# A change to a kernel

A Trainium2 kernel in raw Bass for eight cores. Each change is traced through the code before it is run; then its result is given, and at the end why.

## The inputs

The reference program's inputs, by name, type and shape, before any split over the cores:

~~~text
L0_attn_x: float32 [4, 4096, 1024]
L0_attn_wq: float32 [1024, 1024]
L0_attn_wk: float32 [256, 1024]
L0_attn_wv: float32 [256, 1024]
L0_attn_wo: float32 [1024, 1024]
L0_attn_q_norm_w: float32 [64]
L0_attn_k_norm_w: float32 [64]
L0_ffn_W_r: float32 [1024, 1024]
L0_ffn_W_k: float32 [1024, 1024]
L0_ffn_W_v: float32 [1024, 1024]
L0_ffn_mu_r: float32 [1024]
L0_ffn_mu_k: float32 [1024]
~~~

## The kernel

This version passes the check below. Parts that the changes do not touch are left out, as marked.

~~~python
import numpy as np
import concourse.bass as bass
import concourse.mybir as mybir
from concourse.bass_utils import run_bass_kernel_spmd
F32 = mybir.dt.float32
AF = mybir.ActivationFunctionType
ALU = mybir.AluOpType
D = 1024
NCH = 8
NH = 16
HD = 64
B, L = 4, 4096
CORE_T = 2048
HALO = 16
TILE = 512
NT = CORE_T // TILE
TT = TILE + HALO
BLOCKS = [(0, 112), (112, 112), (224, 112), (336, 112), (448, 64)]
NB = len(BLOCKS)
NSTEP = 2 * NB
NU = 11
NLOAD = 22
NEG = -1e30
SHIFT = 8.0
# ... lines 25 to 47 left out
KQ, QM, QL, F0, F1, R0, R1, O0, O1, W0, W1 = range(NU)
XN, XK, XR, AT, KA = range(5)
PROD = [XN, XN, XN, XK, XK, XR, XR, AT, AT, KA, KA]
LOADS = [[0, 1], [2, 3], [4], [6, 7], [8, 9], [10, 11], [12, 13], [14, 15], [16, 17], [18, 19], [20, 21]]
VLOAD = 5
def build_program():
    nc = bass.Bass("TRN2", target_bir_lowering=False, dynamic_dma_scratch_size=1024)
    xin = nc.dram_tensor("xin", [128, NCH * (CORE_T + HALO)], F32, kind="ExternalInput").ap()
    yout = nc.dram_tensor("yout", [D, CORE_T], F32, kind="ExternalOutput").ap()
    w_all = nc.dram_tensor("w_all", [NLOAD * 128, 2048], F32, kind="ExternalInput").ap()
    c_mask = nc.dram_tensor("c_mask", [128, 1792], F32, kind="ExternalInput").ap()
    c_blk = nc.dram_tensor("c_blk", [128, 128], F32, kind="ExternalInput").ap()
    c_selq = nc.dram_tensor("c_selq", [128, 64], F32, kind="ExternalInput").ap()
    c_selqt = nc.dram_tensor("c_selqt", [128, 256], F32, kind="ExternalInput").ap()
    c_vec = nc.dram_tensor("c_vec", [128, 32], F32, kind="ExternalInput").ap()
    sb = lambda name, shape: nc.alloc_sbuf_tensor(name, shape, F32).ap()
    pm = lambda name, shape: nc.alloc_psum_tensor(name, shape, F32).ap()
    xn = sb("xn", [128, NCH * TT])
    xry = sb("xry", [128, NCH * TILE])
    xkr = sb("xkr", [128, NCH * TILE])
    kact = sb("kact", [128, NCH * TILE])
    qbuf = sb("qbuf", [128, NCH * TILE])
    tbufs = [sb("tbuf0", [128, 4096]), sb("tbuf1", [128, 4096])]
    wslots = [sb("wslot0", [128, 3584]), sb("wslot1", [128, 3584]),
              sb("wslot2", [128, 3584]), sb("wslot3", [128, 3584])]
    u2bufs = [sb("u2buf0", [128, 512]), sb("u2buf1", [128, 512])]
    p5bufs = [sb("p5buf0", [128, 512]), sb("p5buf1", [128, 512])]
    kbuf = sb("kbuf", [128, 2 * TT])
# ... lines 76 to 90 left out
    vec = sb("vec", [128, 32])
    onesd = sb("onesd", [128, 128])
    ones32 = sb("ones32", [128, 32])
    psS = pm("psS", [128, 1024])
    psN = pm("psN", [128, 512])
    psO = pm("psO", [128, 512])
    psD = [pm("psD0", [128, 512]), pm("psD1", [128, 512]), pm("psD2", [128, 512]), pm("psD3", [128, 512])]
    SCALE, EPS_LN, EPS_RMS, ZERO, FIRST = (vec[:, i:i + 1] for i in range(5))
    QNW, KNW = vec[:, 5:6], vec[:, 6:7]
    MUR = [vec[:, 8 + i:9 + i] for i in range(NCH)]
    MUK = [vec[:, 16 + i:17 + i] for i in range(NCH)]
    v3 = lambda ap, n: ap.rearrange("p (c t) -> p c t", t=n)
    ch = lambda buf, ci: buf[:, TILE * ci: TILE * ci + TILE]
    xnc = lambda ci, lo, n: xn[:, TT * ci + lo: TT * ci + lo + n]
    xn3, xry3, xkr3, kact3, qbuf3 = v3(xn, TT), v3(xry, TILE), v3(xkr, TILE), v3(kact, TILE), v3(qbuf, TILE)
    kbuf3, ct3, mask4 = v3(kbuf, TT), v3(pbuf, TILE), v3(mask, 448)
    RAW = {XN: xn3[:, :, HALO:TT], XK: xkr3, XR: xry3, AT: qbuf3, KA: kact3}
    def tparts(tt, prod):
        t4 = tbufs[(5 * tt + prod) % 2].rearrange("p (k c t) -> p k c t", k=4, c=4)
        t3 = t4[:, 2] if prod == XN else RAW[prod][:, 0:4, 256:512]
        return t4[:, 0], t4[:, 1], t3, t4[:, 3]
    sqparts = [kact, tbufs[1]]
    def quarter(j, row, col):
        tok = slice(256 * col, 256 * col + 256)
        if j == KQ:
            ktok = slice(HALO + 256 * col, HALO + 256 * col + 256)
            return [(0, 256, kbuf3[:, row:row + 1, ktok]), (256, 512, qbuf3[:, 4 * row:4 * row + 1, tok])]
        if j == QM:
            return [(0, 512, qbuf3[:, 4 * row + 1:4 * row + 3, tok])]
        if j == QL:
            return [(0, 256, qbuf3[:, 4 * row + 3:4 * row + 4, tok])]
        if j in (F0, F1):
            return [(0, 512, kact3[:, 4 * row + 2 * (j - F0):4 * row + 2 * (j - F0) + 2, tok])]
        if j in (R0, R1):
            return [(0, 512, xkr3[:, 4 * row + 2 * (j - R0):4 * row + 2 * (j - R0) + 2, tok])]
        return [(0, 512, ct3[:, 2 * row:2 * row + 2, tok])]
    width = lambda j: 256 * len(LOADS[j])
    sem = lambda name: nc.semaphore(name).__enter__()
    s_const, s_vec, s_init, s_x = sem("const"), sem("vec"), sem("init"), sem("x")
    s_x0 = [[sem("x0h%dc%d" % (h, i)) for i in range(4)] for h in range(2)]
    s_wa, s_sumx0, s_sumx1 = sem("wa"), sem("sumx0"), sem("sumx1")
    s_w = [sem("w0"), sem("w1"), sem("w2"), sem("w3")]
    s_s12, s_s34 = sem("s12"), sem("s34")
    s_free = [sem("free%d" % i) for i in range(4)]
    s_p1, s_p6, s_p2, s_p7, s_p4, s_p3 = (sem(n) for n in ("p1", "p6", "p2", "p7", "p4", "p3"))
    s_p1c, s_p5, s_p5c = sem("p1c"), sem("p5"), sem("p5c")
    s_u2, s_c22, s_c11, s_c21 = sem("u2"), sem("c22"), sem("c11"), sem("c21")
    s_t = sem("tparts")
    s_xsq, s_sums, s_stat = sem("xsq"), sem("sums"), sem("stat")
    s_msq, s_var, s_std, s_xn = sem("msq"), sem("var"), sem("std"), sem("xn")
    s_lnsq, s_lnadd = sem("lnsq"), sem("lnadd")
    s_ksq, s_kss, s_kstd, s_kn = sem("ksq"), sem("kss"), sem("kstd"), sem("kn")
    s_bhd, s_kh, s_khsq, s_khss, s_khstd = sem("bhd"), sem("kh"), sem("khsq"), sem("khss"), sem("khstd")
    s_qsq, s_qss, s_qstd, s_qrec = sem("qsq"), sem("qss"), sem("qstd"), sem("qrec")
    s_bc, s_bco, s_qn = sem("bc"), sem("bco"), sem("qn")
    s_vmm, s_v, s_halo, s_xk, s_xr = sem("vmm"), sem("v"), sem("halo"), sem("xk"), sem("xr")
    s_ncopy, s_den, s_rec = sem("ncopy"), sem("den"), sem("rec")
    s_s, s_mask, s_exp, s_pv, s_att = sem("s"), sem("mask"), sem("exp"), sem("pv"), sem("att")
    s_kact, s_r = sem("kact"), sem("r")
    s_xres, s_post, s_y, s_tail = sem("xres"), sem("post"), sem("y"), sem("tail")
    PARTS = [(0, HALO + 256), (HALO + 256, 256)]
    PART_PS = [(psS[:, 0:HALO + 256], psS[:, 512:768 + HALO]), (psN[:, 0:256], psO[:, 0:256])]
    order = []
    for tt in range(NT):
        for j in range(NU):
            order += [("G1", tt, j), ("G2", tt, j), ("G3", tt, j)]
            if j == QL:
                order += [("V", tt, g) for g in range(5)] + [("BC", tt, c) for c in (0, 2, 4, 6)]
    BANK = {job: (i % 4, i // 4) for i, job in enumerate(order)}
    def sync_program(e):
        def load_w(tt, pos):
            n = NLOAD * tt + pos
            dst = wslots[n % 4][:, 0:2048]
            e.dma_start(out=dst, in_=w_all[128 * pos:128 * pos + 128, :]).then_inc(s_w[n % 4], 16)
        def x_piece(lo, n):
            return xin[:, NCH * lo:NCH * lo + NCH * n].rearrange("p (c t) -> p c t", t=n)
        def x_tile(tt):
            return x_piece(HALO + TILE * tt, TILE)
        yout3 = yout.rearrange("(c p) t -> p c t", p=128)
        for h, (lo, n) in enumerate(PARTS):
            for i in range(4):
                e.dma_start(out=xn3[:, 2 * i:2 * i + 2, lo:lo + n],
                            in_=x_piece(lo, n)[:, 2 * i:2 * i + 2, :]).then_inc(s_x0[h][i], 16)
            if h == 0:
                e.dma_start(out=vec[:, :], in_=c_vec[:, :]).then_inc(s_vec, 16)
        for n in range(2):
            e.dma_start(out=wslots[n][:, 0:1024], in_=w_all[128 * n:128 * n + 128, 0:1024]).then_inc(s_wa, 16)
        for n in range(2):
            e.dma_start(out=wslots[n][:, 1024:2048], in_=w_all[128 * n:128 * n + 128, 1024:2048]).then_inc(s_w[n], 16)
        e.dma_start(out=blk[:, :], in_=c_blk[:, :]).then_inc(s_const, 16)
        e.dma_start(out=selq[:, :], in_=c_selq[:, :]).then_inc(s_const, 16)
        e.dma_start(out=selqt[:, :], in_=c_selqt[:, :]).then_inc(s_const, 16)
        load_w(0, 2)
        load_w(0, 3)
        e.dma_start(out=mask[:, :], in_=c_mask[:, :]).then_inc(s_const, 16)
        for tt in range(NT):
            u = NU * tt
            e.wait_ge(s_p3, u + KQ + 1)
            if tt == 0:
                e.wait_ge(s_kh, 1)
            load_w(tt, 4)
            load_w(tt, 5)
            e.wait_ge(s_p3, u + QM + 1)
            load_w(tt, 6)
# ... lines 195 to 202 left out
            if tt + 1 < NT:
                e.wait_ge(s_halo, tt + 1)
                e.dma_start(out=xn3[:, :, HALO:TT], in_=x_tile(tt + 1)).then_inc(s_x, 16)
            e.wait_ge(s_p3, u + F1 + 1)
            load_w(tt, 12)
# ... lines 208 to 214 left out
            if tt == 0:
                for (lo, n), skip in zip(PARTS, (HALO, 0)):
                    e.dma_start(out=xry3[:, :, lo + skip - HALO:lo + n - HALO],
                                in_=x_piece(lo, n)[:, :, skip:n]).then_inc(s_xres, 8 * 2)
            else:
                e.dma_start(out=xry3, in_=x_tile(tt)).then_inc(s_xres, 16)
# ... lines 221 to 247 left out
    def tensor_program(e):
        def bank(job):
            b, n = BANK[job]
            if n > 0:
                e.wait_ge(s_free[b], n)
            return psD[b]
        def product(tt, j, group, quad, rhs, first):
            ps = psD[BANK[group, tt, j][0]]
            for i, pos in enumerate(LOADS[j]):
                slot = wslots[(NLOAD * tt + pos) % 4]
                for c in range(4):
                    mm = e.matmul(ps[:, 256 * i:256 * i + 256],
                                  slot[:, 512 * quad + 128 * c:512 * quad + 128 * c + 128], rhs[:, c, :],
                                  start=(first and i == 0 and c == 0), stop=(c == 3), skip_group_check=True)
            return mm
        def front(tt, j):
            prod = PROD[j]
            bank(("G1", tt, j))
            if tt == 0 and j == KQ:
                e.wait_ge(s_wa, 32)
            else:
                for pos in LOADS[j]:
                    n = NLOAD * tt + pos
                    e.wait_ge(s_w[n % 4], 16 * (n // 4 + 1))
            if j == KQ:
                e.wait_ge(s_xn, 2 * tt + 1)
            elif j == F0:
                e.wait_ge(s_xk, tt + 1)
            elif j == R0:
                e.wait_ge(s_xr, tt + 1)
            elif j == O0:
                e.wait_ge(s_att, NB * tt + NB)
            elif j == W0:
                e.wait_ge(s_kact, 4 * tt + 4)
            product(tt, j, "G1", QA11, RAW[prod][:, 0:4, 0:256], True).then_inc(s_p1, 1)
        def weighed(tt, j):
            return (NLOAD - 1) * tt + LOADS[j][-1] + (1 if j <= QL else 0)
        def p5(tt, j):
            bank(("G3", tt, j))
            e.wait_ge(s_s12, weighed(tt, j))
            e.wait_ge(s_t, 4 * (5 * tt + PROD[j]) + 1)
            product(tt, j, "G3", QS1, tparts(tt, PROD[j])[0], True).then_inc(s_p5, 1)
        def p6(tt, j):
            e.wait_ge(s_p1c, NU * tt + j + 1)
            e.wait_ge(s_t, 4 * (5 * tt + PROD[j]) + 2)
            product(tt, j, "G2", QS2, tparts(tt, PROD[j])[1], False).then_inc(s_p6, 1)
        def p2(tt, j):
            if j == KQ:
                e.wait_ge(s_xn, 2 * tt + 2)
            e.wait_ge(s_p1c, NU * tt + j + 1)
            product(tt, j, "G1", QA12, RAW[PROD[j]][:, 4:8, 0:256], False).then_inc(s_p2, 1)
        def p7(tt, j):
            e.wait_ge(s_u2, NU * tt + j + 1)
            e.wait_ge(s_t, 4 * (5 * tt + PROD[j]) + 3)
            e.wait_ge(s_s34, weighed(tt, j))
            product(tt, j, "G2", QS3, tparts(tt, PROD[j])[2], False).then_inc(s_p7, 1)
        def p4(tt, j):
            e.wait_ge(s_c22, NU * tt + j + 1)
            e.wait_ge(s_t, 4 * (5 * tt + PROD[j]) + 4)
            product(tt, j, "G2", QA22, tparts(tt, PROD[j])[3], False).then_inc(s_p4, 1)
        def p4_last(tt, j):
            e.wait_ge(s_mask, NSTEP * tt + NSTEP)
            e.wait_ge(s_t, 4 * (5 * tt + PROD[j]) + 4)
            t4 = tparts(tt, PROD[j])[3]
            for i, pos in enumerate(LOADS[j]):
                slot = wslots[(NLOAD * tt + pos) % 4]
                for c in range(4):
                    mm = e.matmul(psS[:, 512 * i:512 * i + 256],
                                  slot[:, 512 * QA22 + 128 * c:512 * QA22 + 128 * c + 128], t4[:, c, :],
                                  start=(c == 0), stop=(c == 3))
                mm.then_inc(s_tail, 1)
        def p3(tt, j):
            e.wait_ge(s_p5c, NU * tt + j + 1)
            product(tt, j, "G3", QS4, RAW[PROD[j]][:, 4:8, 256:512], False).then_inc(s_p3, 1)
        def values_mm(tt, g):
            qoff, qlen = BLOCKS[g]
            ps = bank(("V", tt, g))
            n = NLOAD * tt + VLOAD
            wv = wslots[n % 4]
            if g == 0:
                e.wait_ge(s_w[n % 4], 16 * (n // 4 + 1))
            for ci in range(NCH):
                mm = e.matmul(ps[0:qlen + HALO, 0:256], xnc(ci, qoff, qlen + HALO),
                              wv[:, 256 * ci:256 * ci + 256], start=(ci == 0), stop=(ci == NCH - 1))
            mm.then_inc(s_vmm, 1)
        def scores(tt, st):
# ... lines 334 to 340 left out
            for par in range(2):
                q4 = qbuf3[64 * par:64 * par + 64, pair:8:2, qoff:qoff + qlen]
                mm = e.matmul(psS[0:kw, 512 * par:512 * par + 4 * qlen],
                              kbuf[64 * par:64 * par + 64, TT * pair + qoff:TT * pair + qoff + kw],
                              q4, start=True, stop=True)
            mm.then_inc(s_s, 1)
        def weigh(tt, st):
# ... lines 348 to 354 left out
            for par in range(2):
                p4 = pbuf[0:kw, 1024 * (st % 2) + 448 * par:1024 * (st % 2) + 448 * par + 4 * qlen]
                mm = e.matmul(psN[64 * par:64 * par + 64, 0:4 * qlen],
                              vbuf[0:kw, 256 * (st // 2) + 128 * pair + 64 * par:256 * (st // 2) + 128 * pair + 64 * par + 64],
                              p4, start=True, stop=True)
            mm.then_inc(s_pv, 1)
            if pair == 1:
                if tt + st > 1:
                    e.wait_ge(s_rec, NB * tt + st // 2)
                for par in range(2):
                    for k in range(2):
                        g = 32 * (2 * par + k)
                        mm = e.matmul(psO[g:g + 32, 0:4 * qlen], ones32[0:kw, :],
                                      pbuf[0:kw, 1024 * k + 448 * par:1024 * k + 448 * par + 4 * qlen],
                                      start=True, stop=True)
                mm.then_inc(s_den, 1)
        def attend(tt, st):
            if st + 1 < NSTEP:
                scores(tt, st + 1)
            weigh(tt, st)
        e.wait_ge(s_init, 1)
        for i in range(4):
            e.matmul(psD[BANK["G2", 0, KQ][0]][:, 128 * i:128 * i + 128], onesd[:, :], onesd[:, :],
                     start=(i == 0), stop=(i == 3), skip_group_check=True)
        for h, (lo, n) in enumerate(PARTS):
            for ci in range(NCH):
                e.wait_ge(s_xsq, NCH * h + ci + 1)
                e.matmul(PART_PS[h][1], onesd[:, :], sqparts[h][:, n * ci:n * ci + n],
                         start=(ci == 0), stop=(ci == NCH - 1))
            e.wait_ge((s_sumx0, s_sumx1)[h], 1)
            e.matmul(PART_PS[h][0], onesd[:, :], sumx[:, lo:lo + n], start=True, stop=True).then_inc(s_stat, 1)
        front(0, KQ)
        for tt in range(NT):
            if tt == 0:
                p2(tt, KQ)
                slot = wslots[0]
                e.wait_ge(s_bhd, 1)
                for i, (quad, rhs) in enumerate(((QA11, xn3[:, 0:4, 0:HALO]), (QA12, xn3[:, 4:8, 0:HALO]))):
                    for c in range(4):
                        e.matmul(psN[:, 0:HALO], slot[:, 512 * quad + 128 * c:512 * quad + 128 * c + 128],
                                 rhs[:, c, :], start=(i == 0 and c == 0), stop=(i == 1 and c == 3))
                e.wait_ge(s_s12, 1)
                for i, (quad, rhs) in enumerate(((QS1, xn3[:, 0:4, 0:HALO]), (QA22, v3(bhd, HALO)))):
                    for c in range(4):
                        mm = e.matmul(psO[:, 0:HALO], slot[:, 512 * quad + 128 * c:512 * quad + 128 * c + 128],
                                      rhs[:, c, :], start=(i == 0 and c == 0), stop=(i == 1 and c == 3))
                mm.then_inc(s_kh, 1)
            p5(tt, KQ)
            p6(tt, KQ)
            if tt > 0:
                p2(tt, KQ)
            p7(tt, KQ)
            front(tt, QM)
            p4(tt, KQ)
            p3(tt, KQ)
            if tt == 0:
                e.wait_ge(s_const, 64)
            p5(tt, QM)
            p6(tt, QM)
            for ko in range(2):
                e.wait_ge(s_ksq, tt + 1)
                e.matmul(psS[:, 512 * ko:512 * ko + 512], blk[:, :], ch(ksq, ko),
                         start=True, stop=True).then_inc(s_kss, 1)
            if tt == 0:
                e.wait_ge(s_khsq, 1)
                e.matmul(psN[:, 0:2 * HALO], blk[:, :], khs[:, :], start=True, stop=True).then_inc(s_khss, 1)
            p2(tt, QM)
            p7(tt, QM)
            front(tt, QL)
            p4(tt, QM)
            p3(tt, QM)
            p5(tt, QL)
            p6(tt, QL)
            p2(tt, QL)
            p7(tt, QL)
            values_mm(tt, 0)
            p4(tt, QL)
            p3(tt, QL)
            values_mm(tt, 1)
            e.wait_ge(s_qsq, 3 * tt + 3)
            if tt == 0:
                e.wait_ge(s_khstd, 1)
            for par in range(2):
                for i in range(4):
                    mm = e.matmul(psN[32 * i:32 * i + 32, :], selq[:, 32 * par:32 * par + 32],
                                  ch(kact, 2 * i + par), start=(par == 0), stop=(par == 1))
            mm.then_inc(s_qss, 1)
# ... lines 442 to 444 left out
            for i in range(4):
                ps = bank(("BC", tt, 2 * i))
                e.matmul(ps[:, :], selqt[32 * i:32 * i + 32, 0:128], qstd[32 * i:32 * i + 32, :],
                         start=True, stop=True).then_inc(s_bc, 1)
            e.wait_ge(s_kstd, tt + 1)
            for i in range(4):
                ps = [psS[:, 0:512], psS[:, 512:1024], psN[:, :], psO[:, :]][i]
                e.matmul(ps, selqt[32 * i:32 * i + 32, 128:256], qstd[32 * i:32 * i + 32, :],
                         start=True, stop=True).then_inc(s_bco, 1)
            front(tt, F0)
            p5(tt, F0)
            scores(tt, 0)
            p6(tt, F0)
            p2(tt, F0)
            attend(tt, 0)
            p7(tt, F0)
# ... lines 461 to 467 left out
            attend(tt, 3)
            p2(tt, F1)
            p7(tt, F1)
            attend(tt, 4)
# ... lines 472 to 498 left out
            if tt + 1 < NT:
                e.wait_ge(s_sums, tt + 1)
                e.matmul(psN[:, :], onesd[:, :], sumx[:, HALO:TT], start=True, stop=True)
                e.matmul(psO[:, :], onesd[:, :], sumsq[:, HALO:TT], start=True, stop=True).then_inc(s_stat, 1)
            p4(tt, O0)
            p3(tt, O0)
# ... lines 505 to 519 left out
    def vector_program(e):
        def bcast(row, n):
            return row.unsqueeze(1).broadcast_to([128, n, row.shape[1]])
        def c22(tt, j):
            n, b = NU * tt + j, BANK["G2", tt, j][0]
            if j > O0:
                e.drain()
            e.wait_ge(s_p7, n + 1)
            e.wait_ge(s_p5c, n + 1)
            for lo, hi, dst in quarter(j, 1, 1):
                op = e.tensor_tensor(dst, v3(psD[b][:, lo:hi], 256), v3(p5bufs[n % 2][:, lo:hi], 256), op=ALU.add)
            op.then_inc(s_c22, 1)
        def c12(tt, j):
            n, b = NU * tt + j, BANK["G3", tt, j][0]
            e.wait_ge(s_p3, n + 1)
            for lo, hi, dst in quarter(j, 0, 1):
                op = e.tensor_tensor(dst, v3(psD[b][:, lo:hi], 256), v3(u2bufs[n % 2][:, lo:hi], 256), op=ALU.add)
            op.then_inc(s_free[b], 1)
        def t12(tt, prod):
            raw, (t1, t2, _, _) = RAW[prod], tparts(tt, prod)
            e.tensor_tensor(t1, raw[:, 0:4, 256:512], raw[:, 0:4, 0:256], op=ALU.subtract).then_inc(s_t, 1)
            e.drain()
            e.tensor_tensor(t2, raw[:, 4:8, 256:512], t1, op=ALU.subtract).then_inc(s_t, 1)
        def t3(tt, prod):
            raw = RAW[prod]
            e.tensor_tensor(tparts(tt, prod)[2], raw[:, 4:8, 256:512], raw[:, 0:4, 256:512],
                            op=ALU.subtract).then_inc(s_t, 1)
        def t4(tt, prod):
            _, t2, _, t4_ = tparts(tt, prod)
            e.drain()
            e.tensor_tensor(t4_, RAW[prod][:, 4:8, 0:256], t2, op=ALU.subtract).then_inc(s_t, 1)
        def shift_diff(c):
            e.tensor_tensor(xry3[:, c:c + 2, :], xn3[:, c:c + 2, HALO:TT], xn3[:, c:c + 2, HALO - 1:TT - 1],
                            op=ALU.subtract)
        def mix(dst, mu, ci):
            return e.scalar_tensor_tensor(ch(dst, ci), ch(xry, ci), mu[ci], xnc(ci, HALO - 1, TILE),
                                          op0=ALU.mult, op1=ALU.add)
        def k_reciprocal(i):
            e.reciprocal(ksq[:, 256 * i:256 * i + 256], ksq[:, 256 * i:256 * i + 256])
        def v_copy(tt, g):
            b, n = BANK["V", tt, g]
            kw = BLOCKS[g][1] + HALO
            e.wait_ge(s_vmm, 5 * tt + g + 1)
            e.tensor_copy(vbuf[0:kw, 256 * g:256 * g + 256], psD[b][0:kw, 0:256]).then_inc(s_free[b], 1)
        def add_mask(tt, st):
# ... lines 565 to 571 left out
            for par in range(2):
                sc = v3(psS[0:kw, 512 * par:512 * par + 4 * qlen], qlen)
                mk = v3(mask[0:kw, 896 * pair + 448 * par:896 * pair + 448 * par + 448], 112)[:, :, 0:qlen]
                pb = v3(pbuf[0:kw, 1024 * (st % 2) + 448 * par:1024 * (st % 2) + 448 * par + 4 * qlen], qlen)
                op = e.scalar_tensor_tensor(pb, sc, SCALE[0:kw, :], mk, op0=ALU.mult, op1=ALU.add)
            op.then_inc(s_mask, 1)
        def denominators(tt, b):
            qlen = BLOCKS[b][1]
            e.drain()
            e.wait_ge(s_den, NB * tt + b + 1)
            e.reciprocal(rden[:, 0:4 * qlen], psO[:, 0:4 * qlen]).then_inc(s_rec, 1)
        def normalise(tt, b, k):
            qoff, qlen = BLOCKS[b]
            e.wait_ge(s_ncopy, NSTEP * tt + 2 * b + k + 1)
            e.drain()
            for row in range(0, 128, 32):
                g = 64 * (row // 64) + 32 * k
                q = qbuf3[row:row + 32, k:8:2, qoff:qoff + qlen]
                op = e.tensor_tensor(q, q, v3(rden[g:g + 32, 0:4 * qlen], qlen), op=ALU.mult)
            if k == 1:
                op.then_inc(s_att, 1)
        def post_o(tt, j):
            if j == O0:
                e.wait_ge(s_xres, 16 * (tt + 2))
            e.drain()
            for row in range(2):
                y = xry3[:, 4 * row + 2 * (j - O0):4 * row + 2 * (j - O0) + 2, :]
                e.tensor_tensor(y, y, ct3[:, 2 * row:2 * row + 2, :], op=ALU.add).then_inc(s_post, 1)
        def post_w(tt, j, row, lo, hi):
            e.wait_ge(s_r, 4 * tt + 4)
            e.wait_ge(s_c11 if row == 0 else s_c21, 4 * tt + 2 + j - W0 + 1)
            e.drain()
            st = slice(4 * row + 2 * (j - W0), 4 * row + 2 * (j - W0) + 2)
            c = ct3[:, 2 * row:2 * row + 2, lo:hi]
            e.tensor_tensor(c, c, xkr3[:, st, lo:hi], op=ALU.mult)
            e.drain()
            e.tensor_tensor(xry3[:, st, lo:hi], xry3[:, st, lo:hi], c, op=ALU.add).then_inc(s_post, 1)
        def sums_x(i):
            x3, s3 = xn3[:, :, HALO:TT], v3(ksq, TILE)
            if i == 0:
                e.tensor_tensor(s3, x3[:, 0:2, :], x3[:, 2:4, :], op=ALU.add)
            elif i < 3:
                e.drain()
                e.tensor_tensor(s3, s3, x3[:, 2 + 2 * i:4 + 2 * i, :], op=ALU.add)
            else:
                e.drain()
                e.tensor_tensor(sumx[:, HALO:TT], ch(ksq, 0), ch(ksq, 1), op=ALU.add)
        def ln_variance(n, ps, lo, hi):
            e.wait_ge(s_msq, n)
            e.scalar_tensor_tensor(lnb[:, lo:hi], ps, EPS_LN, lna[:, lo:hi],
                                   op0=ALU.add, op1=ALU.subtract).then_inc(s_var, 1)
        def ln_centre(c0, c1, ps, lo, hi):
            x = xn3[:, c0:c1, lo:hi]
            e.tensor_tensor(x, x, bcast(ps, c1 - c0), op=ALU.subtract)
        def ln_reciprocal(n, lo, hi):
            e.wait_ge(s_std, n)
            e.reciprocal(lnb[:, lo:hi], lna[:, lo:hi])
        def ln_scale(c0, c1, lo, hi):
            x = xn3[:, c0:c1, lo:hi]
            return e.tensor_tensor(x, x, bcast(lnb[:, lo:hi], c1 - c0), op=ALU.mult)
        e.memset(onesd[:, :], 1.0 / float(D))
        e.memset(ones32[:, :], 1.0).then_inc(s_init, 1)
        (l0, n0), (l1, n1) = PARTS
        acc = v3(ksq[:, 0:2 * n0], n0)
        e.wait_ge(s_x0[0][0], 16)
        e.wait_ge(s_x0[0][1], 16)
        e.tensor_tensor(acc, xn3[:, 0:2, 0:n0], xn3[:, 2:4, 0:n0], op=ALU.add)
        for i in range(2, 4):
            e.wait_ge(s_x0[0][i], 16)
            e.drain()
            e.tensor_tensor(acc, acc, xn3[:, 2 * i:2 * i + 2, 0:n0], op=ALU.add)
        e.drain()
        e.tensor_tensor(sumx[:, 0:n0], acc[:, 0], acc[:, 1], op=ALU.add).then_inc(s_sumx0, 1)
        e.wait_ge(s_vec, 16)
        ln_variance(1, PART_PS[0][1], 0, n0)
        ln_centre(0, 4, PART_PS[0][0], 0, n0)
        ln_reciprocal(1, 0, n0)
        e.drain()
        ln_scale(0, 4, 0, n0).then_inc(s_xn, 1)
        ln_variance(2, PART_PS[1][1], l1, TT)
        ln_centre(4, 8, PART_PS[0][0], 0, n0)
        e.drain()
        ln_scale(4, 8, 0, n0).then_inc(s_xn, 1)
        ln_centre(0, 8, PART_PS[1][0], l1, TT)
        e.drain()
        e.tensor_tensor(v3(bhd, HALO), xn3[:, 4:8, 0:HALO], xn3[:, 0:4, 0:HALO], op=ALU.subtract).then_inc(s_bhd, 1)
        ln_reciprocal(2, l1, TT)
        e.drain()
        ln_scale(0, 8, l1, TT)
        e.drain()
        t12(0, XN)
        t3(0, XN)
        t4(0, XN)
        for tt in range(NT):
            c22(tt, KQ)
            if tt > 0:
                e.wait_ge(s_y, 96 * tt)
            shift_diff(0)
            shift_diff(2)
            shift_diff(4)
            e.drain()
            mix(xkr, MUK, 0)
            c12(tt, KQ)
            shift_diff(6)
            mix(xkr, MUK, 1)
            e.drain()
            for ci in range(2, 6):
                mix(xkr, MUK, ci)
            c22(tt, QM)
            for ci in range(6, 8):
                op = mix(xkr, MUK, ci)
            op.then_inc(s_xk, 1)
            e.wait_ge(s_kstd, tt + 1)
            k_reciprocal(0)
            c12(tt, QM)
            for ci in range(4):
                mix(xry, MUR, ci)
            c22(tt, QL)
            for ci in range(4, 8):
                op = mix(xry, MUR, ci)
            op.then_inc(s_xr, 1)
            c12(tt, QL)
# ... lines 694 to 698 left out
            if tt == 0:
# ... lines 700 to 702 left out
                e.scalar_tensor_tensor(kbuf3[:, :, 0:HALO], kbuf3[:, :, 0:HALO], KNW,
                                       v3(khs, HALO), op0=ALU.mult, op1=ALU.mult)
            e.drain()
            e.scalar_tensor_tensor(kbuf3[:, :, HALO:TT], kbuf3[:, :, HALO:TT], KNW,
                                   v3(ksq, TILE), op0=ALU.mult, op1=ALU.mult).then_inc(s_kn, 1)
            v_copy(tt, 2)
            e.wait_ge(s_qstd, tt + 1)
            e.reciprocal(qstd[:, :], qstd[:, :]).then_inc(s_qrec, 1)
            v_copy(tt, 3)
            t12(tt, XK)
            v_copy(tt, 4)
            e.drain().then_inc(s_v, 1)
            e.tensor_copy(xn3[:, :, 0:HALO], xn3[:, :, TILE:TT]).then_inc(s_halo, 1)
            for i in range(4):
                b = BANK["BC", tt, 2 * i][0]
# ... lines 718 to 772 left out
            if tt + 1 < NT:
                e.wait_ge(s_lnsq, 2 * tt + 1)
                e.drain()
                e.tensor_tensor(ksq[:, :], pbuf[:, 0:1024], pbuf[:, 1024:2048], op=ALU.add).then_inc(s_lnadd, 1)
            c12(tt, R1)
            if tt + 1 < NT:
# ... lines 779 to 782 left out
            if tt + 1 < NT:
                e.drain()
                e.tensor_tensor(sumsq[:, HALO:TT], ch(ksq, 0), ch(ksq, 1), op=ALU.add).then_inc(s_sums, 1)
                t4(tt, AT)
            e.wait_ge(s_kact, 4 * tt + 4)
# ... lines 788 to 807 left out
            if tt + 1 < NT:
                e.drain()
                ln_scale(0, 4, HALO, TT).then_inc(s_xn, 1)
                ln_scale(4, 8, HALO, TT).then_inc(s_xn, 1)
            c22(tt, W0)
            for j in (W0, W1):
# ... lines 814 to 823 left out
        for i in range(2):
# ... lines 825 to 827 left out
            e.drain()
            e.tensor_tensor(xry3[:, st, 0:256], xry3[:, st, 0:256], ct3[:, 2 + i, 0:256], op=ALU.add).then_inc(s_post, 1)
    def scalar_program(e):
        def p1_copy(tt, j):
            w = width(j)
            b, n = BANK["G2", tt, j]
            e.wait_ge(s_p1, NU * tt + j + 1)
            if n > 0:
                e.wait_ge(s_free[b], n)
            e.copy(psD[b][:, 0:w], psD[BANK["G1", tt, j][0]][:, 0:w]).then_inc(s_p1c, 1)
        def p5_copy(tt, j):
            w, n = width(j), NU * tt + j
            e.wait_ge(s_p5, n + 1)
            if n > 1:
                e.wait_ge(s_c22, n - 1)
            e.copy(p5bufs[n % 2][:, 0:w], psD[BANK["G3", tt, j][0]][:, 0:w]).then_inc(s_p5c, 1)
        def u2(tt, j):
            w, n = width(j), NU * tt + j
            e.wait_ge(s_p6, n + 1)
            if n > 1:
                b, k = BANK["G3", (n - 2) // NU, (n - 2) % NU]
                e.wait_ge(s_free[b], k + 1)
            e.copy(u2bufs[n % 2][:, 0:w], psD[BANK["G2", tt, j][0]][:, 0:w]).then_inc(s_u2, 1)
        def evacuate(j):
            return AF.Relu if j in (F0, F1) else AF.Copy
        def c11(tt, j):
            b = BANK["G1", tt, j][0]
            e.wait_ge(s_p2, NU * tt + j + 1)
            if j == O0 and tt + 1 < NT:
                e.wait_ge(s_sums, tt + 1)
            if j > O0:
                e.wait_ge(s_post, 10 * tt + (2, 4, 7)[j - O1])
            for lo, hi, dst in quarter(j, 0, 0):
                op = e.activation(dst, v3(psD[b][:, lo:hi], 256), evacuate(j))
            op.then_inc(s_free[b], 1)
            if j >= O0:
                e.drain().then_inc(s_c11, 1)
        def c21(tt, j):
            b = BANK["G2", tt, j][0]
            if tt + 1 == NT and j == W1:
                e.wait_ge(s_c22, NU * tt + j + 1)
            else:
                e.wait_ge(s_p4, NU * tt + j + 1)
            for lo, hi, dst in quarter(j, 1, 0):
                op = e.activation(dst, v3(psD[b][:, lo:hi], 256), evacuate(j))
            op.then_inc(s_free[b], 1)
            if j >= O0:
                e.drain().then_inc(s_c21, 1)
        def finished(tt, j):
            b, n = BANK["G3", tt, j]
            e.wait_ge(s_free[b], n + 1)
            e.drain()
        def exps(tt, st):
            qlen = BLOCKS[st // 2][1]
            kw = qlen + HALO
            e.wait_ge(s_mask, NSTEP * tt + st + 1)
            pb = v3(pbuf[0:kw, 1024 * (st % 2):1024 * (st % 2) + 896], 448)[:, :, 0:4 * qlen]
            bias = FIRST if tt == 0 and st < 2 else ZERO
            e.activation(pb, pb, AF.Exp, bias=bias[0:kw, :]).then_inc(s_exp, 1)
        def take(tt, st):
            qoff, qlen = BLOCKS[st // 2]
            e.wait_ge(s_pv, NSTEP * tt + st + 1)
            e.copy(qbuf3[:, st % 2:8:2, qoff:qoff + qlen], v3(psN[:, 0:4 * qlen], qlen)).then_inc(s_ncopy, 1)
        def square_relu(tt, j, row):
            if row == 0:
                finished(tt, j)
            k = kact3[:, 4 * row + 2 * (j - F0):4 * row + 2 * (j - F0) + 2, :]
            e.activation(k[:, :, 256:512], k[:, :, 256:512], AF.Relu)
            e.drain()
            e.activation(k, k, AF.Square).then_inc(s_kact, 1)
        def sigmoid(tt, j):
            finished(tt, j)
            for row in range(2):
                r = xkr3[:, 4 * row + 2 * (j - R0):4 * row + 2 * (j - R0) + 2, :]
                e.activation(r, r, AF.Sigmoid).then_inc(s_r, 1)
        def ln_square(n, ps, lo, hi):
            e.wait_ge(s_stat, n)
            e.activation(lna[:, lo:hi], ps, AF.Square).then_inc(s_msq, 1)
        def ln_std(n, lo, hi):
            e.wait_ge(s_var, n)
            e.activation(lna[:, lo:hi], lnb[:, lo:hi], AF.Sqrt).then_inc(s_std, 1)
        e.wait_ge(s_init, 1)
        e.activation(qstd[:, 0:32], ones32[:, :], AF.Square)
        for h, (lo, n) in enumerate(PARTS):
            for ci in range(NCH):
                e.wait_ge(s_x0[h][ci // 2], 16)
                e.activation(sqparts[h][:, n * ci:n * ci + n], xnc(ci, lo, n), AF.Square).then_inc(s_xsq, 1)
                if h == 1 and ci == 2:
                    ln_square(1, PART_PS[0][0], 0, PARTS[0][1])
                elif h == 1 and ci == 4:
                    ln_std(1, 0, PARTS[0][1])
        ln_square(2, PART_PS[1][0], PARTS[1][0], TT)
        ln_std(2, PARTS[1][0], TT)
        e.wait_ge(s_vec, 16)
        p1_copy(0, KQ)
        for tt in range(NT):
            p5_copy(tt, KQ)
            u2(tt, KQ)
            c11(tt, KQ)
            p1_copy(tt, QM)
            c21(tt, KQ)
            finished(tt, KQ)
            e.activation(v3(ksq, TILE), kbuf3[:, :, HALO:TT], AF.Square).then_inc(s_ksq, 1)
            if tt == 0:
                e.wait_ge(s_kh, 1)
                for ko in range(2):
                    ps = (psN, psO)[ko]
                    e.copy(kbuf[:, TT * ko:TT * ko + HALO], ps[:, 0:HALO])
                    op = e.activation(khs[:, HALO * ko:HALO * ko + HALO], ps[:, 0:HALO], AF.Square)
                op.then_inc(s_khsq, 1)
            e.activation(kact3[:, 0:8:4, :], qbuf3[:, 0:8:4, :], AF.Square).then_inc(s_qsq, 1)
            p5_copy(tt, QM)
            u2(tt, QM)
            c11(tt, QM)
            e.wait_ge(s_kss, 2 * tt + 2)
            e.activation(ksq[:, :], psS[:, :], AF.Sqrt, bias=EPS_RMS).then_inc(s_kstd, 1)
            if tt == 0:
                e.wait_ge(s_khss, 1)
                e.activation(khs[:, :], psN[:, 0:2 * HALO], AF.Sqrt, bias=EPS_RMS).then_inc(s_khstd, 1)
            p1_copy(tt, QL)
            c21(tt, QM)
            finished(tt, QM)
            for row in range(2):
                st = slice(4 * row + 1, 4 * row + 3)
                op = e.activation(kact3[:, st, :], qbuf3[:, st, :], AF.Square)
            op.then_inc(s_qsq, 1)
            p5_copy(tt, QL)
            u2(tt, QL)
            c11(tt, QL)
            c21(tt, QL)
            finished(tt, QL)
            e.activation(kact3[:, 3:8:4, :], qbuf3[:, 3:8:4, :], AF.Square).then_inc(s_qsq, 1)
            e.wait_ge(s_qss, tt + 1)
            e.activation(qstd[:, :], psN[:, :], AF.Sqrt, bias=EPS_RMS).then_inc(s_qstd, 1)
            p1_copy(tt, F0)
            exps(tt, 0)
# ... lines 964 to 1002 left out
            if tt + 1 < NT:
# ... lines 1004 to 1006 left out
                e.wait_ge(s_den, NB * tt + NB)
                e.activation(v3(pbuf, TILE), xn3[:, 0:4, HALO:TT], AF.Square).then_inc(s_lnsq, 1)
            p5_copy(tt, R1)
            u2(tt, R1)
# ... lines 1011 to 1013 left out
            if tt + 1 < NT:
                e.wait_ge(s_lnadd, tt + 1)
                e.activation(v3(pbuf, TILE), xn3[:, 4:8, HALO:TT], AF.Square).then_inc(s_lnsq, 1)
            sigmoid(tt, R1)
            p5_copy(tt, O0)
# ... lines 1019 to 1022 left out
            if tt + 1 < NT:
                ln_square(tt + 3, psN[:, :], HALO, TT)
                ln_std(tt + 3, HALO, TT)
            p5_copy(tt, O1)
# ... lines 1027 to 1032 left out
            c11(tt, W0)
            p1_copy(tt, W1)
            c21(tt, W0)
            p5_copy(tt, W1)
            u2(tt, W1)
            c11(tt, W1)
            if tt + 1 < NT:
                p1_copy(tt + 1, KQ)
            c21(tt, W1)
    def gpsimd_program(e):
        def weight_sums(n, first, second):
            a11, a12, a22, a21, s1, s2, s4 = (wslots[n % 4][:, 512 * i:512 * i + 512] for i in range(7))
            if first:
                e.tensor_tensor(s1, a21, a22, op=ALU.add)
                e.drain()
                e.tensor_tensor(s2, s1, a11, op=ALU.subtract).then_inc(s_s12, 1)
            if second:
                e.tensor_tensor(a21, a11, a21, op=ALU.subtract)
                e.drain()
                e.tensor_tensor(s4, a12, s2, op=ALU.subtract).then_inc(s_s34, 1)
        lo, n = PARTS[1]
        acc = v3(u2bufs[0], n)
        e.wait_ge(s_x0[1][0], 16)
        e.wait_ge(s_x0[1][1], 16)
        e.tensor_tensor(acc, xn3[:, 0:2, lo:lo + n], xn3[:, 2:4, lo:lo + n], op=ALU.add)
        for i in range(2, 4):
            e.wait_ge(s_x0[1][i], 16)
            e.drain()
            e.tensor_tensor(acc, acc, xn3[:, 2 * i:2 * i + 2, lo:lo + n], op=ALU.add)
        e.drain()
        e.tensor_tensor(sumx[:, lo:lo + n], acc[:, 0], acc[:, 1], op=ALU.add).then_inc(s_sumx1, 1)
        e.wait_ge(s_wa, 32)
        for n in range(2):
            e.wait_ge(s_w[n], 16)
            weight_sums(n, True, False)
        for n in range(2):
            weight_sums(n, False, True)
        for tt in range(NT):
            for pos in range(2 if tt == 0 else 0, NLOAD):
                if pos == VLOAD:
                    continue
                n = NLOAD * tt + pos
                if n == 2:
                    e.wait_ge(s_t, 2)
                e.wait_ge(s_w[n % 4], 16 * (n // 4 + 1))
                weight_sums(n, True, True)
    with nc.Block() as block:
        block.sync(sync_program)
        block.tensor(tensor_program)
        block.vector(vector_program)
# ... lines 1083 to 1085 left out
_NC_CACHE = [None]
def kernel(L0_attn_x, L0_attn_wq, L0_attn_wk, L0_attn_wv, L0_attn_wo,
# ... lines 1088 to 1090 left out
    def units(w, half):
        w = np.asarray(w, dtype=np.float32)
        out = []
        for u in range(half // 128):
            quads = [w[r * half + 128 * u:r * half + 128 * u + 128, 512 * c:512 * c + 512]
                     for r, c in ((0, 0), (0, 1), (1, 1), (1, 0))]
            q = np.stack([a.T.reshape(4, 128, 128) for a in quads])
            out.append(q.transpose(2, 0, 1, 3).reshape(128, 2048))
        return out
    wv = np.asarray(L0_attn_wv, dtype=np.float32).T.reshape(NCH, 128, 256).transpose(1, 0, 2).reshape(128, 2048)
    w_all = np.ascontiguousarray(np.concatenate(
        units(L0_attn_wk, 128) + units(L0_attn_wq, 512) + [wv] + units(L0_ffn_W_k, 512)
# ... lines 1103 to 1105 left out
    for c in range(8):
# ... lines 1107 to 1111 left out
        else:
            xcore = xt[:, CORE_T - HALO: 2 * CORE_T]
        x3 = xcore.reshape(NCH, 128, CORE_T + HALO).transpose(1, 0, 2)
        cuts = [0, HALO + 256] + [HALO + TILE * t for t in range(1, NT + 1)]
        xcore = np.concatenate([x3[:, :, a:b].reshape(128, -1) for a, b in zip(cuts[:-1], cuts[1:])], axis=1)
# ... lines 1117 to 1120 left out
        vec[:, 5] = np.tile(np.asarray(L0_attn_q_norm_w, dtype=np.float32), 2)
        vec[:, 6] = np.tile(np.asarray(L0_attn_k_norm_w, dtype=np.float32), 2)
# ... lines 1123 to 1139 left out
~~~

## The check

Each version is built for the chip and then run in the instruction-level simulator with its race detector on. The run must end, and the outputs must be finite and agree with the reference within bounds. A version can fail by a data race, a semaphore race, a deadlock, NaN or inf, wrong values, a read of memory that it has not written, or a refusal by the build. The simulator fills memory that was never written with NaN and refuses most reads of bytes that still belong to an earlier tile. The race detector takes semaphore waits and drains, with what follows from them, as order. Queue order serves between TensorE's matmuls and transposes, except in the row-tile case below; on another engine it does not order a compute instruction's write after an earlier compute instruction's read, whatever the distance. It also counts as data races, when nothing orders them, two engines on one PSUM bank and 32-partition quadrant, reads included; two matmuls from different row tiles of one tiling mode into one bank and quadrant; and two Pool instructions in which different Q7 cores both read or both write the same 16 partitions, the cores being counted from each operand's start partition. A wait on an engine's compute instruction covers its earlier compute instructions. Most reads of SBUF or PSUM bytes last written under another tensor's name are refused, padding included.

## Change 1, to the kernel above

~~~diff
--- before.py
+++ after.py
@@ -109,6 +109,7 @@
         t4 = tbufs[(5 * tt + prod) % 2].rearrange("p (k c t) -> p k c t", k=4, c=4)
         t3 = t4[:, 2] if prod == XN else RAW[prod][:, 0:4, 256:512]
         return t4[:, 0], t4[:, 1], t3, t4[:, 3]
+    XSTAGE = [xry, xkr]
     sqparts = [kact, tbufs[1]]
     def quarter(j, row, col):
         tok = slice(256 * col, 256 * col + 256)
@@ -127,7 +128,7 @@
     width = lambda j: 256 * len(LOADS[j])
     sem = lambda name: nc.semaphore(name).__enter__()
     s_const, s_vec, s_init, s_x = sem("const"), sem("vec"), sem("init"), sem("x")
-    s_x0 = [[sem("x0h%dc%d" % (h, i)) for i in range(4)] for h in range(2)]
+    s_x0 = [[sem("x0h%dc%d" % (h, i)) for i in range(2)] for h in range(2)]
     s_wa, s_sumx0, s_sumx1 = sem("wa"), sem("sumx0"), sem("sumx1")
     s_w = [sem("w0"), sem("w1"), sem("w2"), sem("w3")]
     s_s12, s_s34 = sem("s12"), sem("s34")
@@ -168,9 +169,9 @@
             return x_piece(HALO + TILE * tt, TILE)
         yout3 = yout.rearrange("(c p) t -> p c t", p=128)
         for h, (lo, n) in enumerate(PARTS):
-            for i in range(4):
-                e.dma_start(out=xn3[:, 2 * i:2 * i + 2, lo:lo + n],
-                            in_=x_piece(lo, n)[:, 2 * i:2 * i + 2, :]).then_inc(s_x0[h][i], 16)
+            for i in range(2):
+                e.dma_start(out=XSTAGE[h][:, 4 * n * i:4 * n * i + 4 * n],
+                            in_=xin[:, NCH * lo + 4 * n * i:NCH * lo + 4 * n * i + 4 * n]).then_inc(s_x0[h][i], 16)
             if h == 0:
                 e.dma_start(out=vec[:, :], in_=c_vec[:, :]).then_inc(s_vec, 16)
         for n in range(2):
@@ -386,13 +387,14 @@
         front(0, KQ)
         for tt in range(NT):
             if tt == 0:
-                p2(tt, KQ)
                 slot = wslots[0]
-                e.wait_ge(s_bhd, 1)
+                e.wait_ge(s_xn, 2)
                 for i, (quad, rhs) in enumerate(((QA11, xn3[:, 0:4, 0:HALO]), (QA12, xn3[:, 4:8, 0:HALO]))):
                     for c in range(4):
-                        e.matmul(psN[:, 0:HALO], slot[:, 512 * quad + 128 * c:512 * quad + 128 * c + 128],
+                        e.matmul(psN[:, 256:256 + HALO], slot[:, 512 * quad + 128 * c:512 * quad + 128 * c + 128],
                                  rhs[:, c, :], start=(i == 0 and c == 0), stop=(i == 1 and c == 3))
+                p2(tt, KQ)
+                e.wait_ge(s_bhd, 1)
                 e.wait_ge(s_s12, 1)
                 for i, (quad, rhs) in enumerate(((QS1, xn3[:, 0:4, 0:HALO]), (QA22, v3(bhd, HALO)))):
                     for c in range(4):
@@ -632,34 +634,44 @@
         e.memset(onesd[:, :], 1.0 / float(D))
         e.memset(ones32[:, :], 1.0).then_inc(s_init, 1)
         (l0, n0), (l1, n1) = PARTS
+        x0, x1 = (v3(XSTAGE[h][:, 0:NCH * n], n) for h, (_, n) in enumerate(PARTS))
         acc = v3(ksq[:, 0:2 * n0], n0)
         e.wait_ge(s_x0[0][0], 16)
-        e.wait_ge(s_x0[0][1], 16)
-        e.tensor_tensor(acc, xn3[:, 0:2, 0:n0], xn3[:, 2:4, 0:n0], op=ALU.add)
+        e.tensor_tensor(acc, x0[:, 0:2, :], x0[:, 2:4, :], op=ALU.add)
         for i in range(2, 4):
-            e.wait_ge(s_x0[0][i], 16)
-            e.drain()
-            e.tensor_tensor(acc, acc, xn3[:, 2 * i:2 * i + 2, 0:n0], op=ALU.add)
+            e.wait_ge(s_x0[0][1], 16)
+            e.drain()
+            e.tensor_tensor(acc, acc, x0[:, 2 * i:2 * i + 2, :], op=ALU.add)
         e.drain()
         e.tensor_tensor(sumx[:, 0:n0], acc[:, 0], acc[:, 1], op=ALU.add).then_inc(s_sumx0, 1)
         e.wait_ge(s_vec, 16)
+        def centre_first(h, c0, c1):
+            lo, n = PARTS[h]
+            e.tensor_tensor(xn3[:, c0:c1, lo:lo + n], (x0, x1)[h][:, c0:c1, :], bcast(PART_PS[h][0], c1 - c0),
+                            op=ALU.subtract)
         ln_variance(1, PART_PS[0][1], 0, n0)
-        ln_centre(0, 4, PART_PS[0][0], 0, n0)
+        centre_first(0, 0, 4)
         ln_reciprocal(1, 0, n0)
         e.drain()
         ln_scale(0, 4, 0, n0).then_inc(s_xn, 1)
-        ln_variance(2, PART_PS[1][1], l1, TT)
-        ln_centre(4, 8, PART_PS[0][0], 0, n0)
+        centre_first(0, 4, 8)
         e.drain()
         ln_scale(4, 8, 0, n0).then_inc(s_xn, 1)
-        ln_centre(0, 8, PART_PS[1][0], l1, TT)
+        ln_variance(2, PART_PS[1][1], l1, TT)
+        centre_first(1, 0, 4)
         e.drain()
         e.tensor_tensor(v3(bhd, HALO), xn3[:, 4:8, 0:HALO], xn3[:, 0:4, 0:HALO], op=ALU.subtract).then_inc(s_bhd, 1)
         ln_reciprocal(2, l1, TT)
         e.drain()
-        ln_scale(0, 8, l1, TT)
+        ln_scale(0, 4, l1, TT)
         e.drain()
-        t12(0, XN)
+        raw, (t1, t2, _, _) = RAW[XN], tparts(0, XN)
+        e.tensor_tensor(t1, raw[:, 0:4, 256:512], raw[:, 0:4, 0:256], op=ALU.subtract).then_inc(s_t, 1)
+        centre_first(1, 4, 8)
+        e.drain()
+        ln_scale(4, 8, l1, TT)
+        e.drain()
+        e.tensor_tensor(t2, raw[:, 4:8, 256:512], t1, op=ALU.subtract).then_inc(s_t, 1)
         t3(0, XN)
         t4(0, XN)
         for tt in range(NT):
@@ -910,8 +922,8 @@
         e.activation(qstd[:, 0:32], ones32[:, :], AF.Square)
         for h, (lo, n) in enumerate(PARTS):
             for ci in range(NCH):
-                e.wait_ge(s_x0[h][ci // 2], 16)
-                e.activation(sqparts[h][:, n * ci:n * ci + n], xnc(ci, lo, n), AF.Square).then_inc(s_xsq, 1)
+                e.wait_ge(s_x0[h][ci // 4], 16)
+                e.activation(sqparts[h][:, n * ci:n * ci + n], XSTAGE[h][:, n * ci:n * ci + n], AF.Square).then_inc(s_xsq, 1)
                 if h == 1 and ci == 2:
                     ln_square(1, PART_PS[0][0], 0, PARTS[0][1])
                 elif h == 1 and ci == 4:
@@ -1051,14 +1063,13 @@
                 e.drain()
                 e.tensor_tensor(s4, a12, s2, op=ALU.subtract).then_inc(s_s34, 1)
         lo, n = PARTS[1]
-        acc = v3(u2bufs[0], n)
+        acc, x1 = v3(u2bufs[0], n), v3(XSTAGE[1][:, 0:NCH * n], n)
         e.wait_ge(s_x0[1][0], 16)
-        e.wait_ge(s_x0[1][1], 16)
-        e.tensor_tensor(acc, xn3[:, 0:2, lo:lo + n], xn3[:, 2:4, lo:lo + n], op=ALU.add)
+        e.tensor_tensor(acc, x1[:, 0:2, :], x1[:, 2:4, :], op=ALU.add)
         for i in range(2, 4):
-            e.wait_ge(s_x0[1][i], 16)
-            e.drain()
-            e.tensor_tensor(acc, acc, xn3[:, 2 * i:2 * i + 2, lo:lo + n], op=ALU.add)
+            e.wait_ge(s_x0[1][1], 16)
+            e.drain()
+            e.tensor_tensor(acc, acc, x1[:, 2 * i:2 * i + 2, :], op=ALU.add)
         e.drain()
         e.tensor_tensor(sumx[:, lo:lo + n], acc[:, 0], acc[:, 1], op=ALU.add).then_inc(s_sumx1, 1)
         e.wait_ge(s_wa, 32)
~~~

### Trace

1. Hunks in order.
 - `XSTAGE = [xry, xkr]`, a name for two existing SBUF buffers.
 - `s_x0` shrinks from 4 to 2 semaphores per part.
 - The first x loads go to `XSTAGE[h]` in two flat DMAs per part instead of four into `xn3`.
 - Tensor queue: the KQ halo group moves ahead of `p2(0, KQ)`, waits `s_xn >= 2` instead of `s_bhd >= 1`, and writes `psN[:, 256:256 + HALO]` instead of `psN[:, 0:HALO]`. `s_bhd` is now waited for before the `psO` halo group.
 - Vector prologue: sums read `x0`; `centre_first` subtracts from staging into `xn3`; `ln_variance(2, ...)` moves after the second `s_xn`; part 1 is split into channels 0 to 4 and 4 to 8; t1 and t2 are written out inline.
 - Scalar squares read `XSTAGE[h]` with `s_x0[h][ci // 4]`.
 - Pool sums read `x1`, a view of `xkr`.

2. Staging shapes. `xry` and `xkr` have 8 * 512 = 4096 columns. Part 0 has n = 272, so its DMAs fill 0:1088 and 1088:2176 from `xin` columns 0:1088 and 1088:2176. Part 1 has lo = 272, n = 256: columns 0:1024 and 1024:2048 from `xin` 2176:3200 and 3200:4224. `x_piece` used the same "(c t)" order with t = n, so channel ci sits at n * ci, matching the scalar read `XSTAGE[h][:, n * ci:n * ci + n]`. Shapes agree, and all reads are of bytes those DMAs wrote.

3. Load semaphores. Each of the four gets one increment of 16. Scalar takes index ci // 4: channels 0 to 3 use load 0, 4 to 7 use load 1, matching four channels per DMA. Vector and Pool wait for load 0 before channels 0:4, and for load 1 at i = 2 and again at i = 3; the second wait is already met. No index above 1 remains in the printed users.

4. Are all `xn` bytes written before being read in the prologue, now that no DMA fills them there? `centre_first(0, 0, 4)` and `(0, 4, 8)` write 0:272, and `centre_first(1, 0, 4)` and `(1, 4, 8)` write 272:528. `front(0, KQ)` reads channels 0:4, columns 16:272, after `s_xn >= 1`; `p2` reads channels 4:8 after `s_xn >= 2`. `p3(0, KQ)` reads channels 4:8, columns 272:528; it sits behind `p6` on the tensor queue, which waits `s_t >= 2`, and t2 follows `ln_scale(4, 8, l1, TT)` and a drain. Covered.

5. Can staging be overwritten while still being read? `shift_diff` writes `xry` after `c22(0, KQ)`. Scalar's part 0 squares precede `ln_square(1)` on its queue, whose `s_msq` vector waited for; vector's own reads have drains between. `mix(xkr, MUK, 0)` writes `xkr`: scalar's part 1 squares precede `ln_square(2)`, and Pool's reads reach vector through `s_sumx1`, the tensor's `s_stat`, then `s_msq >= 2`. Both buffers are free by then.

6. Vector's inline order. `centre_first(1, 0, 4)`, drain, `bhd` (which reads part 0 columns 0:16, scaled before that drain), reciprocal, drain, `ln_scale(0, 4, ...)`, drain, t1, `centre_first(1, 4, 8)`, drain, scale, drain, t2. Each read-after-write has a drain. `s_t` reaches 1 at t1 and 2 at t2, as `t12` did. Pool's `s_t >= 2` wait for n = 2 still gets its increment.

7. The moved halo group and bank `psN`. `psN` is 512 fp32 columns, 2 KiB, one bank; the Trainium skill's PSUM page says accesses must be kept apart by bank and quadrant, not by address, disjoint columns included. `PART_PS[1][0]` is `psN[:, 0:256]`. Who reads it? Scalar's `ln_square(2, PART_PS[1][0], ...)`, and vector's `centre_first(1, 0, 4)` and `centre_first(1, 4, 8)` via `bcast(PART_PS[h][0], c1 - c0)`.
 The halo matmuls now write `psN[:, 256:272]`, all 128 partitions, after `e.wait_ge(s_xn, 2)`. Does that value imply the reads are done? Vector's queue: `ln_scale(4, 8, 0, n0).then_inc(s_xn, 1)` makes it 2; only afterwards come `ln_variance(2, ...)`, then `centre_first(1, 0, 4)`, then much later `centre_first(1, 4, 8)`. So at `s_xn = 2` neither `psN` read by vector has been issued.

8. Could the opposite order be forced, vector waiting for the halo matmuls? Before `centre_first(1, 0, 4)` vector waits `s_msq >= 2`, which comes from `s_stat >= 2`, incremented by the tensor queue's part 1 sum matmul, before `front(0, KQ)`. That precedes the halo group and says nothing about it. Between the two centrings vector waits only for `s_std >= 2`, also from that chain. The halo group's own increment is `s_kh`, from the later `psO` group, and the vector prologue never waits for it.
 So tensor writes and vector reads of one bank and all four quadrants stand unordered. In the old code `s_bhd` followed `ln_centre(0, 8, PART_PS[1][0], ...)` and a drain, which ordered them; the moved wait now protects only `psO`.

9. Scalar's `ln_square(2)` reads the same bank. `s_xn = 2` depends on `s_std >= 1`, issued by scalar at ci == 4 of part 1, before `ln_square(2)`. Nothing puts that read before or after the halo write either: a second unordered pair.

10. `psO`, for comparison. Its halo group waits `s_bhd >= 1`; the last prologue reader is `ln_variance(2, PART_PS[1][1], ...)`, followed by a drain before the `bhd` subtract. That bank is ordered.

11. Who reads the halo result? Scalar, after `s_kh >= 1`: `ps = (psN, psO)[ko]`, then `e.copy(kbuf[:, TT * ko:TT * ko + HALO], ps[:, 0:HALO])` and the Square into `khs` from `ps[:, 0:HALO]`. No hunk touches these lines. For ko = 0 they read `psN[:, 0:16]`, which still holds the part 1 mean from the statistics matmul; columns 256:272 have no printed reader. The halo keys in `kbuf` columns 0:16 are therefore finite but wrong, which feeds the first block's scores on cores with a real halo.

12. Weighing. Two faults stand. The halo keys read from the wrong columns would give wrong values at the final comparison. Earlier, in the prologue, tensor writes `psN` while vector (twice) and scalar read that bank with no wait between, on every schedule, and the check counts shared bank and quadrant as a data race even with disjoint columns. The forecast is that the race detector reports `psN` first.

Verdict before the run: it fails with a data race (chance of passing: 2 in 100).

### Result

The version failed with a data race.

~~~text
PsumBankConflict: PSUM bank conflict (core 0): PE WRITE(psN) and the earlier Activation READ(psN) both use PSUM bank 2, partitions 0-31, and nothing orders them: the earlier instruction is Activation instruction #20 and engine PE is only synchronized with Activation instructions through #19.
Prior Instruction I-5473 : ACT Activation out=[dt.float32@lna_set+272:[[528, 128], [1, 256]]] in=[dt.float32@psN_set:[[512, 128], [1, 256]], 0, 1, 0] func=ActivationFunctionType.Square  update:S[msq]++1
Current Instruction I-312 :  PE Matmult out=[dt.float32@psN_set+256:[[512, 128], [1, 16]]] in=[dt.float32@xn_set:[[4224, 128], [1, 16]], dt.float32@wslot0_set:[[3584, 128], [1, 128]]] start_tensor_calc=True stop_tensor_calc=False tile_size=(128, 128) tile_position=(0, 0) 
~~~

## Trying a fix

Step 9 found this pair: I-312 is the halo matmul into `psN` at column 256, I-5473 is Activation #20, `ln_square(2)`; PE knows Activation only through #19. Steps 7 and 11 add the vector reads and wrong columns. An early halo group needs a bank free at `s_xn >= 2`: `psS`.

~~~diff
--- before.py
+++ after.py
@@ -392,5 +392,5 @@
                 for i, (quad, rhs) in enumerate(((QA11, xn3[:, 0:4, 0:HALO]), (QA12, xn3[:, 4:8, 0:HALO]))):
                     for c in range(4):
-                        e.matmul(psN[:, 256:256 + HALO], slot[:, 512 * quad + 128 * c:512 * quad + 128 * c + 128],
+                        e.matmul(psS[:, 0:HALO], slot[:, 512 * quad + 128 * c:512 * quad + 128 * c + 128],
                                  rhs[:, c, :], start=(i == 0 and c == 0), stop=(i == 1 and c == 3))
                 p2(tt, KQ)
@@ -414,4 +414,6 @@
             p5(tt, QM)
             p6(tt, QM)
+            if tt == 0:
+                e.wait_ge(s_khsq, 1)
             for ko in range(2):
                 e.wait_ge(s_ksq, tt + 1)
@@ -944,5 +946,5 @@
                 e.wait_ge(s_kh, 1)
                 for ko in range(2):
-                    ps = (psN, psO)[ko]
+                    ps = (psS, psO)[ko]
                     e.copy(kbuf[:, TT * ko:TT * ko + HALO], ps[:, 0:HALO])
                     op = e.activation(khs[:, HALO * ko:HALO * ko + HALO], ps[:, 0:HALO], AF.Square)
~~~

`s_xn >= 2` follows every part 0 read of `psS`, by vector and, through `s_msq`, by scalar. Scalar now reads the columns the halo group wrote. The new risk is the `blk` matmul overwriting `psS` before those halo reads, since `s_ksq` comes before them; the added `s_khsq` wait closes it, and scalar needs nothing later from the tensor queue to reach that increment. A fault hidden elsewhere in the staged prologue remains possible but unlikely. Chance of passing: 91 in 100.

The patched version passed the check.

The pass confirms that the first bank of `psS` is free at `s_xn >= 2` and that writer and reader now agree; the patched version was not run on a chip. The patch cures the fault and keeps the early halo group. It gives up an overlap in tile 0: both `blk` matmuls wait for scalar's halo reads. The older `s_khsq` wait stays, already met.

## Why change 1 failed

The deciding rule, in the check and the Trainium skill's PSUM page, is bank and quadrant, not address: columns 256:272 do not separate the accesses.

Before the change, `e.wait_ge(s_bhd, 1)` stood in front of the group. Vector's `bhd` subtract came after its wait for `s_msq` at 2 and its drained centring of part 1, so both engines' reads of the bank were ordered before the write.

A chip would be harmed if the accesses overlap: that page reports `PSUM_COLLISION` and wrong reads.

The trace in hindsight. Steps 7 to 9 decided it, and step 9 has the exact pair in the message. Step 7's vector pairs, `centre_first(1, 0, 4)` and `centre_first(1, 4, 8)`, are unordered by the code too, but the run names only the scalar one.

Step 11's second fault, halo keys read from `psN[:, 0:16]` while written at 256:272, is sound by the code, but no run showed it. The patched version does not have it: it writes and reads `psS[:, 0:HALO]`. Step 11's limit to "cores with a real halo" is a guess, as `kernel` is partly left out.

To carry over. When a matmul group moves ahead of the wait that guarded it, list every other engine's reads and writes of its whole PSUM bank in the quadrants that the group writes. Check that each is ordered before the group, as by the new wait, or after it by a wait of its own; unused columns of that bank give no protection.
